# A change to a kernel

A Trainium2 kernel in raw Bass. Each change is traced through the code before it is run; then its result is given, and at the end why.

## The inputs

From the reference program:

~~~python
kernel_name = 'mk_gps_d4_gnn_r16_3df359'
~~~

The reference program's inputs, by name, type and shape:

~~~text
x: float32 [512, 768]
src: int32 [16384]
dst: int32 [16384]
L0_gnn_W1: float32 [768, 6144]
L0_gnn_a_src1: float32 [8, 768]
L0_gnn_a_dst1: float32 [8, 768]
L0_gnn_b1: float32 [6144]
L0_gnn_W2: float32 [6144, 768]
L0_gnn_a_src2: float32 [1, 768]
L0_gnn_a_dst2: float32 [1, 768]
L0_gnn_b2: float32 [768]
L0_mix_ln1_g: float32 [768]
L0_mix_ln1_b: float32 [768]
L0_mix_qkv_w: float32 [768, 2304]
L0_mix_qkv_b: float32 [2304]
L0_mix_w_orf: float32 [12, 64, 384]
L0_mix_proj_w: float32 [768, 768]
L0_mix_proj_b: float32 [768]
L0_mix_ln2_g: float32 [768]
L0_mix_ln2_b: float32 [768]
L0_mix_fc1_w: float32 [768, 3072]
L0_mix_fc1_b: float32 [3072]
L0_mix_fc2_w: float32 [3072, 768]
L0_mix_fc2_b: float32 [768]
L0_ffn_input_ids: int32 [1, 128]
L0_ffn_gate_w: float32 [768, 8]
L0_ffn_gate_bias: float32 [8]
L0_ffn_w1: float32 [8, 768, 192]
L0_ffn_w2: float32 [8, 192, 768]
L0_ffn_w3: float32 [8, 768, 192]
L0_ffn_w1s: float32 [768, 192]
L0_ffn_w2s: float32 [192, 768]
L0_ffn_w3s: float32 [768, 192]
L1_gnn_W1: float32 [768, 768]
L1_gnn_a_src1: float32 [8, 96]
L1_gnn_a_dst1: float32 [8, 96]
L1_gnn_b1: float32 [768]
L1_gnn_W2: float32 [768, 768]
L1_gnn_a_src2: float32 [1, 768]
L1_gnn_a_dst2: float32 [1, 768]
L1_gnn_b2: float32 [768]
L1_mix_ln_gamma: float32 [768]
L1_mix_ln_beta: float32 [768]
L1_mix_w_qkv: float32 [2304, 768]
L1_mix_w_proj: float32 [768, 768]
L1_mix_b_proj: float32 [768]
L1_ffn_fc1_w: float32 [192, 768]
L1_ffn_fc1_b: float32 [192]
L1_ffn_fc2_w: float32 [768, 192]
L1_ffn_fc2_b: float32 [768]
L1_ffn_gate_pair: float32 [6, 2, 768]
L1_ffn_atom_in_w: float32 [5, 192, 768]
L1_ffn_atom_in_b: float32 [5, 192]
L1_ffn_atom_out_w: float32 [5, 768, 192]
L1_ffn_atom_out_b: float32 [5, 768]
L1_ffn_balance_bias: float32 [6, 2]
L2_gnn_W: float32 [768, 768]
L2_gnn_b: float32 [768]
L2_mix_Wq: float32 [768, 768]
L2_mix_bq: float32 [768]
L2_mix_Wk: float32 [768, 768]
L2_mix_bk: float32 [768]
L2_mix_Wv: float32 [768, 768]
L2_mix_bv: float32 [768]
L2_mix_Wo: float32 [768, 768]
L2_mix_bo: float32 [768]
L2_ffn_shared_gate: float32 [768, 1536]
L2_ffn_shared_up: float32 [768, 1536]
L2_ffn_shared_down: float32 [1536, 768]
L2_ffn_routed_gate: float32 [3, 768, 1536]
L2_ffn_routed_up: float32 [3, 768, 1536]
L2_ffn_routed_down: float32 [3, 1536, 768]
L2_ffn_router_w: float32 [768, 3]
L2_ffn_routing_bias: float32 [3]
L3_gnn_W: float32 [768, 768]
L3_gnn_b: float32 [768]
L3_mix_qkv_w: float32 [768, 2304]
L3_mix_qkv_b: float32 [2304]
L3_mix_proj_w: float32 [768, 768]
L3_mix_proj_b: float32 [768]
L3_mix_fc1_w: float32 [768, 3072]
L3_mix_fc1_b: float32 [3072]
L3_mix_fc2_w: float32 [3072, 768]
L3_mix_fc2_b: float32 [768]
L3_mix_ln1_w: float32 [768]
L3_mix_ln1_b: float32 [768]
L3_mix_ln2_w: float32 [768]
L3_mix_ln2_b: float32 [768]
L3_ffn_router_w: float32 [768, 8]
L3_ffn_w1: float32 [8, 768, 192]
L3_ffn_b1: float32 [8, 192]
L3_ffn_w2: float32 [8, 192, 768]
L3_ffn_b2: float32 [8, 768]
~~~

## The kernel

This version passes the check below. Parts that the changes do not touch are left out, as marked.

~~~python
from contextlib import ExitStack, contextmanager
import concourse.bass as bass
import numpy as np
from concourse import mybir
F32 = mybir.dt.float32
F32R = mybir.dt.float32r
BF16 = mybir.dt.bfloat16
I32 = mybir.dt.int32
I16 = mybir.dt.int16
ALU = mybir.AluOpType
ACT = mybir.ActivationFunctionType
AX_X = mybir.AxisListType.X
P = 128
N = 512
D = 768
KC = D // P
NT = N // P
# ... lines 18 to 22 left out
GAT = 8
# ... lines 24 to 39 left out
COL = {}
# ... lines 41 to 45 left out
ROW_L0, ROW_L0B, ROW_L1, ROW_L1B, ROW_KV0, ROW_KV1, ROW_KV2, ROW_KV3, NROWS = 0, 8, 9, 10, 11, 12, 13, 14, 15
# ... lines 47 to 52 left out
        self.seen, self.i, self.per, self.pending = {}, None, {}, {}
    def due(self, sem, k=1):
        n = self.seen[sem.name] = self.seen.get(sem.name, 0) + k
        return n if self.i is None else self.i * self.per.get(sem.name, 0) + n
# ... lines 57 to 59 left out
    def step(self, ins):
        ins.then_inc(self.own, 1)
        self.eng.wait_ge(self.own, self.due(self.own))
# ... lines 63 to 66 left out
        before, held = dict(self.seen), dict(self.pending)
# ... lines 68 to 78 left out
LOOP_EVENTS = {
# ... lines 80 to 83 left out
    "experts0/act": {"dve_to_act": 6, "tile_for_act": 6, "bank_free_by_act0": 1, "bank_free_by_act1": 1,
        "bank_free_by_act2": 1, "bank_free_by_act3": 1, "bank_free_by_act4": 1, "bank_free_by_act5": 1},
# ... lines 86 to 88 left out
    "attention1/act": {"dve_to_act": 6, "tile_for_act": 2, "bank_free_by_act3": 1, "bank_free_by_act0": 1},
    "attention1/dve": {"dve_own": 2, "tile_for_dve": 10, "bank_free_by_dve0": 1, "bank_free_by_dve1": 2,
        "bank_free_by_dve2": 1, "bank_free_by_dve3": 1, "bank_free_by_dve4": 2, "bank_free_by_dve5": 1,
        "act_to_dve": 8, "bank_free_by_dve6": 1, "bank_free_by_dve7": 1},
# ... lines 93 to 103 left out
    "attention2/act": {"dve_to_act": 6, "tile_for_act": 2, "bank_free_by_act3": 1, "bank_free_by_act0": 1},
    "experts2/act": {"dve_to_act": 6, "tile_for_act": 6, "bank_free_by_act3": 1, "bank_free_by_act4": 1,
        "bank_free_by_act5": 1, "bank_free_by_act0": 1, "bank_free_by_act1": 1, "bank_free_by_act2": 1},
    "attention3/act": {"dve_to_act": 6, "tile_for_act": 2, "bank_free_by_act3": 1, "bank_free_by_act0": 1},
    "mlp3/act": {"tile_for_act": 6, "act_own": 6},
    "attention2/dve": {"dve_own": 2, "tile_for_dve": 10, "bank_free_by_dve0": 1, "bank_free_by_dve1": 2,
        "bank_free_by_dve2": 1, "bank_free_by_dve3": 1, "bank_free_by_dve4": 2, "bank_free_by_dve5": 1,
# ... lines 111 to 122 stand in the diff
    stretches = []
    for p in parts:
# ... lines 125 to 130 left out
    with ctx:
        def sb(name, shape, dt=F32, where=ctx):
            return where.enter_context(nc.sbuf_tensor(name, shape, dt))
        def sem(name):
            return ctx.enter_context(nc.semaphore(name))
# ... lines 136 to 139 left out
        acc = sb("acc", [P, KC, N])
        scr = sb("scr", [P, KC, N])
        with ExitStack() as s:
            aux_r = sb("aux_r", [P, 4, N], F32R, s)
        aux = sb("aux", [P, 4, N])
        with ExitStack() as s:
            A, B, H = ((sb(f"{n}_hi", [P, KC, N], F32R, s), sb(f"{n}_lo", [P, KC, N], F32R, s)) for n in "ABH")
        exp_02, head_f, exp_1 = ((sb(f"{n}_0", [P, KC, N]), sb(f"{n}_1", [P, KC, N])) for n in ("exp_02", "head_f", "exp_1"))
        with ExitStack() as s:
            x_n = sb("x_n", [P, NT, D], F32R, s)
        w1_ring = sb("w1_ring", [P, 4, D])
# ... lines 151 to 156 stand in the diff
        cols = sb("cols", [P, NCOL])
        small = sb("small", [P, KC, NSMALL])
# ... lines 159 to 164 left out
        ident = sb("ident", [P, P])
        ones = sb("ones", [P, P])
        ones_r = sb("ones_r", [P, P], F32R)
        ones_b = sb("ones_b", [P, 2], BF16)
        nv = sb("nv", [P, 16, NT])
# ... lines 170 to 213 left out
        ps = ctx.enter_context(nc.psum_tensor("ps", [P, 8, N], F32))
# ... lines 215 to 223 left out
        GAT_W1 = GAT * KC
# ... lines 225 to 229 left out
        def gat_w1(k):
            return w1_ring[:, k] if k < 4 else head_f[k - 4][:, :, :].rearrange("p k n -> p (k n)")[:, 0:D]
# ... lines 232 to 242 left out
        loaded, edges_in, rows_in, sel_in = (sem(n) for n in ("loaded", "edges_in", "rows_in", "sel_in"))
        orf_in = [sem(f"orf_in{b}") for b in range(2)]
        k2_made, q2_made = sem("k2_made"), sem("q2_made")
        setup_done = sem("setup_done")
        hot_made, hot_used = sem("hot_made"), sem("hot_used")
        pool_done = sem("pool_done")
        raw_in = [sem(f"raw_in{b}") for b in range(6)]
        w_high, w_split, w_used = sem("w_high"), sem("w_split"), sem("w_used")
        raw_used = sem("raw_used")
        tile_for = {"act": sem("tile_for_act"), "dve": sem("tile_for_dve")}
        bank_free = {r: [sem(f"bank_free_by_{r}{b}") for b in range(8)] for r in ("act", "dve")}
        act_to_dve, act_to_pe = sem("act_to_dve"), sem("act_to_pe")
        dve_to_act, dve_to_pe = sem("dve_to_act"), sem("dve_to_pe")
        rows_free, orf_free = sem("rows_free"), sem("orf_free")
        act_own, dve_own = sem("act_own"), sem("dve_own")
        stored = sem("stored")
# ... lines 259 to 264 stand in the diff
        logits_out, row_terms, row_sets = sem("logits_out"), sem("row_terms"), sem("row_sets")
        exps_merged, inv_made = sem("exps_merged"), sem("inv_made")
# ... lines 267 to 287 left out
        def _(pool):
            pool.memset(ident[:, :], 0.0).then_inc(pool_done, 1)
# ... lines 290 to 293 left out
            pool.memset(ones[:, :], 1.0).then_inc(setup_done, 1)
            pool.memset(ones_r[:, :].bitcast(F32), 1.0).then_inc(setup_done, 1)
            pool.memset(ones_b[:, :], 1.0).then_inc(setup_done, 1)
            pool.memset(nv[:, :, :], 0.0).then_inc(setup_done, 1)
# ... lines 298 to 313 left out
        def _(pe):
            S = Side(pe, "pe", None, LOOP_EVENTS)
            S.pending = {}
            def use(b):
                if S.pending.get(b):
                    reader = S.pending.pop(b)
                    pe.wait_ge(bank_free[reader][b], S.due(bank_free[reader][b]))
            def done(mm, b, reader):
                mm.then_inc(tile_for[reader], 1)
                S.pending[b] = reader
# ... lines 324 to 348 left out
            def mm3(o, wh, wl, xh, xl, first, last):
                mm = pe.matmul(o, wh, xh, start=first, stop=False, skip_group_check=True)
                if owed[0]:
                    mm.then_inc(w_used, owed[0])
                    owed[0] = 0
                pe.matmul(o, wh, xl, start=False, stop=False, skip_group_check=True)
                return pe.matmul(o, wl, xh, start=False, stop=last, skip_group_check=True)
            def tile_t(b, g, j, X, reader, chunks=range(KC), c0=0, c1=N, since=None, mid=None):
                use(b)
                for n, k in enumerate(chunks):
                    if since:
                        pe.wait_ge(dve_to_pe, since[k])
# ... lines 361 to 365 left out
            def chunks_due():
                return [S.due(dve_to_pe) for k in range(KC)]
            def turn_t(X, reader, since=None, last=True, staged=False, after=None, behind_chunk=None, halfway=None):
                if since:
                    blocks(3)
                    if staged:
                        pe.wait_ge(dve_to_pe, since[2])
                    for j in range(3):
                        use(j)
                    for k in range(KC):
                        pe.wait_ge(dve_to_pe, since[k])
# ... lines 377 to 385 left out
                for g in range(1 if since else 0, 2):
                    for j in range(3):
                        blocks()
                        tile_t(3 * g + j, g, j, X, reader, mid=(lambda: halfway(3 * g + j)) if halfway else None)
# ... lines 390 to 396 stand in the diff
                if since:
# ... lines 398 to 400 left out
                    for k in range(KC):
                        pe.wait_ge(dve_to_pe, since[k])
                        for m in range(NT):
                            c = slice(m * P, m * P + P)
                            mm = mm3(ps[:, m, 0:384].rearrange("p (j c) -> p j c", j=3), X[0][:, k, c], X[1][:, k, c],
# ... lines 406 to 411 stand in the diff
                for g in range(1 if since else 0, 2):
                    blocks(3)
                    for m in range(NT):
# ... lines 415 to 417 left out
                        c = slice(m * P, m * P + P)
# ... lines 419 to 447 stand in the diff
                    pe.wait_ge(act_to_pe, S.due(act_to_pe))
                    mm = pe.matmul(ps[:, 7], ones[:, :], aux[:, j % 4], start=j == 0, stop=j == KC - 1,
                                   skip_group_check=True)
                    if j < 2:
                        mm.then_inc(tile_for["act"], 1)
# ... lines 453 to 459 stand in the diff
                    pe.wait_ge(loaded, 64)
# ... lines 461 to 466 left out
                if e % 2 == 0 and 0 <= j < KC:
                    if j == 0:
                        use(7)
                    pe.wait_ge(act_to_pe, S.due(act_to_pe))
# ... lines 471 to 477 left out
            norm_src, normed = [x], [0] * KC
# ... lines 479 to 482 left out
            def gat_rows(g):
                if g == 0:
                    bcast(6, "dve")
                else:
                    bcast(2, "act")
                    bcast(3, "act", 1)
# ... lines 489 to 741 left out
            def transposes(src, reader, dst_tile_free=True):
                for j in range(KC):
                    use(j)
                    for m in range(NT):
                        mm = pe.transpose(ps[:, j, m * P:m * P + P], src(m, j), ident[:, :])
                    done(mm, j, reader)
# ... lines 748 to 776 left out
            def unpend():
                for b in list(S.pending):
                    use(b)
# ... lines 780 to 803 left out
            def gat_head_rows(h):
                pe.wait_ge(row_sets, h // 4 + 1)
                for r in range(2):
                    b = (6 if h % 2 else 2) + r
                    use(b)
                    if owed[0]:
                        pe.matmul(ps[0:2, b, 0:2], ones_b[:, :], ones_b[:, :], start=True, stop=True,
                                  skip_group_check=True).then_inc(w_used, owed[0])
# ... lines 812 to 828 left out
            def gat_product(h):
# ... lines 830 to 833 left out
                for m in range(NT):
                    for k in range(NT):
                        mm = pe.matmul(ps[:, b, m * P:m * P + C2], e_one[h % 4](k)[:, m * P:m * P + P],
                                       head_n[k // 2][:, k % 2, h], start=k == 0, stop=k == NT - 1, skip_group_check=True)
                done(mm, b, "dve")
# ... lines 839 to 847 stand in the diff
                norm_of(acc)
                for i in range(3):
                    turn_t(B, "act", None if i else normed, last=False)
# ... lines 851 to 876 left out
                gat_rows(0)
                gat_rows(1)
# ... lines 879 to 885 stand in the diff
                    blocks()
# ... lines 887 to 907 left out
            if part("mix1"):
                since = linear_attention(B, "attention1")
# ... lines 910 to 930 left out
            if part("gnn1"):
                def beside_features(t):
# ... lines 933 to 936 left out
                    if t == 5:
                        pe.wait_ge(act_to_pe, S.due(act_to_pe))
                    if t in (5, 6):
# ... lines 940 to 963 stand in the diff
                def class_gates():
                    pe.wait_ge(dve_to_pe, S.due(dve_to_pe))
# ... lines 966 to 970 left out
                for i in range(2 * KC):
# ... lines 972 to 976 left out
                    mm = pe.matmul(ps[0:8, 2 + h, 0:480], acc[:, k, 0:8], w[:, P:P + 480], start=k == 0, stop=k == KC - 1,
                                   skip_group_check=True)
# ... lines 979 to 997 left out
                for f in range(KC):
                    use(f)
                    for k in range(2):
                        if f == 0:
                            pe.wait_ge(act_to_pe, S.due(act_to_pe))
                        mm = pe.matmul(ps[:, f], raw_at(k)[:, f * P:f * P + P], scr[:, k], start=k == 0, stop=k == 1,
                                       skip_group_check=True)
# ... lines 1005 to 1009 left out
                for h in range(2):
                    use(h)
                    mm = pe.matmul(ps[0:8, h, 0:384], cls_w[:, :], atom_b[:, h * 384:h * 384 + 384], start=True, stop=False,
                                   skip_group_check=True)
# ... lines 1014 to 1033 left out
            if part("gnn2"):
                turn_n(A, "act", since=normed)
                graph_t("dve", True)
# ... lines 1037 to 1043 stand in the diff
            plain = norm_twice()
            if part("mix3"):
                turn_t(H, "dve", linear_attention(B, "attention3"))
            if part("gnn3"):
                def sums_of_acc(g, m):
# ... lines 1049 to 1056 left out
                    if g == 1 and m in (1, 3):
                        for j in range(4) if m == 1 else range(4, KC):
                            pe.wait_ge(act_to_pe, S.due(act_to_pe))
                            mm = pe.matmul(ps[:, 7], ones[:, :], aux[:, j % 4], start=j == 0, stop=j == KC - 1,
                                           skip_group_check=True)
# ... lines 1062 to 1065 left out
                turn_n(A, "act", mid=sums_of_acc, since=plain, last=False, freed_by="dve")
                graph_t("dve", True)
                normed[:] = chunks_due()
# ... lines 1069 to 1075 stand in the diff
                use(6)
                for m in range(NT):
# ... lines 1078 to 1081 left out
                for j in range(KC):
                    use(j)
                    for h in range(2):
                        bn = B[h][:, :, :].rearrange("p k n -> p (k n)").rearrange("p (m d) -> p m d", m=NT)
# ... lines 1086 to 1092 left out
                def slots_up(m):
                    use(m)
                    for c in range(3):
                        i = 3 * m + c
                        whole_block(turn + i // 6, i % 6)
                        for q in range(4):
                            e, k = (4 * c + q) // KC, (4 * c + q) % KC
                            if m == 0 and e == 0:
                                pe.wait_ge(act_to_pe, S.due(act_to_pe))
                            mm = pe.matmul(ps[64 * e:64 * e + 64, m, 0:FF], acc[:, k, m * P + 64 * e:m * P + 64 * e + 64],
                                           raw_at(i % 6)[:, q * FF:q * FF + FF], start=k == 0, stop=k == KC - 1,
                                           skip_group_check=True)
# ... lines 1105 to 1116 left out
                def slots_down(m):
                    banks = ((0, 1), (2, 3), (4, 5), (0, 1))[m]
                    pe.wait_ge(act_to_pe, S.due(act_to_pe))
# ... lines 1120 to 1165 left out
        def _(act):
# ... lines 1167 to 1169 left out
            def freed(ins, b):
                ins.then_inc(bank_free["act"][b], 1)
                act.wait_ge(bank_free["act"][b], S.due(bank_free["act"][b]))
            def mark(sem):
                marks[0] = (marks[0] + 1) % 7
                act.activation(junk[:, marks[0]:marks[0] + 1], ones[0:1, 0:1], ACT.Copy).then_inc(sem, 1)
            def load_rows(n):
                if not first_rows[0]:
                    act.wait_ge(rows_free, S.due(rows_free))
                first_rows[0] = False
                n = bass.ds(n, 1)
                act.dma_start(rows[:, :, :], t["rows"][n].rearrange("o a d -> (o a) d").partition_broadcast(P))\
                   .then_inc(rows_in, 16)
            def col(name, n=0):
                c = COL[name] + n
                return cols[:, c:c + 1] if isinstance(c, int) else cols[:, bass.ds(c, 1)]
# ... lines 1186 to 1188 left out
            def norm(src, dst, X, beta=None):
                for j in range(KC):
                    act.wait_ge(dve_to_act, S.due(dve_to_act))
                    if j >= 4:
                        act.wait_ge(tile_for["act"], S.due(tile_for["act"]))
                    act.activation(aux[:, j % 4], scr[:, j], ACT.Square).then_inc(act_to_pe, 1)
                act.wait_ge(dve_to_act, S.due(dve_to_act))
                act.activation(row[:, :], row[:, :], ACT.Sqrt).then_inc(act_to_dve, 1)
                if X:
                    for j in range(KC):
                        act.wait_ge(dve_to_act, S.due(dve_to_act))
                        bias = {"bias": col(beta, j)} if beta else {}
                        act.activation(X[0][:, j], dst[:, j], ACT.Identity, **bias).then_inc(act_to_dve, 1)
# ... lines 1202 to 1217 left out
            def features_n():
                sn = scr[:, :, :].rearrange("p k n -> p (k n)").rearrange("p (m d) -> p m d", m=NT)
                bn = B[0][:, :, :].rearrange("p k n -> p (k n)").rearrange("p (m d) -> p m d", m=NT)
                for g in range(2):
                    for m in range(NT):
                        c = slice(384 * g, 384 * g + 384)
                        b = (4 * g + m) % 6
                        act.wait_ge(tile_for["act"], S.due(tile_for["act"]))
                        freed(act.copy(sn[:, m, c], ps[:, b, 0:384]), b)
                        act.copy(bn[:, m, c], sn[:, m, c]).then_inc(act_to_dve, 1)
# ... lines 1228 to 1320 left out
            def gat_scaled(h):
                accn = acc[:, :, :].rearrange("p k n -> p (k n)").rearrange("p (m d) -> p m d", m=NT)
                act.wait_ge(inv_made, h + 1)
                for m in range(NT):
                    ins = act.activation(accn[:, m, h * C1:h * C1 + C1], ps[:, h % 2, m * P:m * P + C1], ACT.Identity,
                                         scale=gat_inv[:, h % 2, m:m + 1])
                freed(ins, h % 2)
# ... lines 1328 to 1421 left out
            def experts(what, n):
                with S.loop(what, n) as i:
                    gated_high(KC)
            def gated_high(chunks):
                for j in range(chunks):
                    act.wait_ge(tile_for["act"], S.due(tile_for["act"]))
                    freed(act.activation(scr[:, j], ps[:, j], ACT.Silu), j)
                for j in range(chunks):
                    high(H[0][:, j], scr[:, j])
# ... lines 1431 to 1445 left out
            if "mix0" in parts:
# ... lines 1447 to 1466 left out
                bn = B[0][:, :, :].rearrange("p k n -> p (k n)").rearrange("p (m d) -> p m d", m=NT)
                for m in range(NT):
                    act.wait_ge(dve_to_act, S.due(dve_to_act))
                    act.copy(bn[:, m], an[:, m]).then_inc(act_to_dve, 1)
                edge_weights()
            if "ffn0" in parts:
# ... lines 1473 to 1479 left out
                act.activation(gate_s[:, 2], gate_s[:, 1], ACT.Exp, scale=-1.0).then_inc(act_to_dve, 1)
                act.wait_ge(dve_to_act, S.due(dve_to_act))
                S.step(act.activation(gate_s[:, 4], gate_s[:, 3], ACT.Ln))
                mark(act_to_dve)
# ... lines 1484 to 1492 stand in the diff
                load_rows(ROW_KV1)
                linear_attention("attention1", "zero")
            if "gnn1" in parts:
# ... lines 1496 to 1508 left out
                gat_scaled(0)
# ... lines 1510 to 1526 stand in the diff
                act.dma_start(route[:, :], t["route"]).then_inc(sel_in, 16)
                act.wait_ge(dve_to_act, S.due(dve_to_act))
                act.activation(row[:, :], row[:, :], ACT.Sqrt).then_inc(act_to_dve, 1)
# ... lines 1530 to 1532 left out
                act.activation(rt[:, 3, 0:6], rt[:, 2, 0:6], ACT.Exp).then_inc(act_to_dve, 1)
# ... lines 1534 to 1540 left out
            def spread_high():
                for m in range(NT):
                    act.copy(e_hi[:, m], spread[:, m]).then_inc(act_to_dve, 1)
# ... lines 1544 to 1551 left out
            if "ffn2" in parts:
                norm(x, acc, A)
                act.wait_ge(dve_to_act, S.due(dve_to_act))
                act.activation(gate_s[:, 2, :, 0:3], gate_s[:, 1, :, 0:3], ACT.Exp, scale=-1.0).then_inc(act_to_dve, 1)
# ... lines 1556 to 1561 left out
            if "gnn3" in parts:
                spread_high()
                def nodes_of(g, tiles):
                    for m in tiles:
                        act.wait_ge(tile_for["act"], S.due(tile_for["act"]))
                        act.copy(bn[:, m, 384 * g:384 * g + 384], ps[:, (4 * g + m) % 6, 0:384]).then_inc(act_to_dve, 1)
# ... lines 1568 to 1637 left out
        def _(dve):
# ... lines 1639 to 1642 left out
            def freed(ins, b):
                ins.then_inc(bank_free["dve"][b], 1)
                dve.wait_ge(bank_free["dve"][b], S.due(bank_free["dve"][b]))
            def mark(sem):
                marks[0] = (marks[0] + 1) % 7
                dve.memset(junk[:, 8 + marks[0]:9 + marks[0]], 0.0).then_inc(sem, 1)
            def col(name, n=0):
                c = COL[name] + n
                return cols[:, c:c + 1] if isinstance(c, int) else cols[:, bass.ds(c, 1)]
# ... lines 1652 to 1658 left out
            def norm(src, dst, X, eps, gamma=None, beta=None):
                centred(src)
                scaled(dst, X, eps, gamma, beta)
# ... lines 1662 to 1763 left out
            def features_n(whole=None, marked=False):
                for g in range(2):
                    for m in range(NT):
                        c = slice(384 * g, 384 * g + 384)
                        dve.wait_ge(act_to_dve, S.due(act_to_dve))
                        if g == 1 and whole:
                            whole(m)
                        ins = dve.tensor_tensor(bn[1][:, m, c], sn[:, m, c], bn[0][:, m, c], ALU.subtract)
                    if marked:
                        ins.then_inc(dve_to_pe, 1)
                return ins
            def terms(src, m):
                if m == 0:
                    dve.wait_ge(rows_in, S.due(rows_in, 16))
                spare = edge_w[0][:, :, :].rearrange("p m n -> p (m n)")
                for r in range(2):
                    ins = dve.tensor_tensor_reduce(spare[:, r * D:r * D + D], src[:, m], rows[:, r], 1.0, 0.0, ALU.mult, ALU.add,
                                                   nv[:, r, m:m + 1])
                S.step(ins)
                if m == NT - 1:
                    mark(rows_free)
# ... lines 1785 to 1787 left out
            def source_row(u=0):
                diagonals(nv[:, 8 * u], 2 * u)
# ... lines 1790 to 1874 left out
            def head_low(m):
                if m != NT - 2:
                    dve.wait_ge(exps_made, S.due(exps_made))
                dve.tensor_tensor(e_lo[:, m], scr[:, m], e_hi[:, m], ALU.subtract).then_inc(e_split, 1)
# ... lines 1879 to 1886 left out
            def aggregated():
                for s in range(KC + 1):
                    if s < KC:
                        dve.wait_ge(tile_for["dve"], S.due(tile_for["dve"]))
                        dve.tensor_tensor(ps[:, s], ps[:, s], row[:, :], ALU.mult).then_inc(dve_to_act, 1)
# ... lines 1892 to 1915 left out
            def add_n(g, tiles=range(NT)):
                for m in tiles:
                    b = (4 * g + m) % 6
# ... lines 1919 to 1926 stand in the diff
                                                       op0=ALU.add, op1=ALU.add)
                    else:
                        ins = dve.tensor_tensor(dst[:, j], ps[:, j], dst[:, j], ALU.add)
                    freed(ins, j)
# ... lines 1931 to 1952 left out
            def patches(j):
# ... lines 1954 to 1964 stand in the diff
                def values(group):
                    for m in range(NT):
# ... lines 1967 to 1993 left out
                def out_low(c):
                    dve.wait_ge(act_to_dve, S.due(act_to_dve))
                    dve.tensor_tensor(H[1][:, c], aux[:, 3], H[0][:, c], ALU.subtract).then_inc(dve_to_pe, 1)
# ... lines 1997 to 1999 left out
                dve.wait_ge(rows_in, S.due(rows_in, 16))
# ... lines 2001 to 2026 left out
            def linear_attention(what, eps):
# ... lines 2028 to 2032 left out
                dve.wait_ge(rows_in, S.due(rows_in, 16))
                with S.loop(what, 3) as i:
# ... lines 2035 to 2066 left out
                    for g in range(2):
                        dve.wait_ge(act_to_dve, S.due(act_to_dve))
                        f = bass.ds(2 * i + g, 1)
                        dve.tensor_tensor(H[1][:, f].rearrange("p o n -> p (o n)"), aux[:, 2 + g],
                                          H[0][:, f].rearrange("p o n -> p (o n)"), ALU.subtract).then_inc(dve_to_pe, 1)
                mark(rows_free)
            def gelu_mlp(what, bias):
                for j in range(KC):
                    ins = dve.scalar_tensor_tensor(out=x[:, j], in0=acc[:, j], scalar=col(bias, j), in1=x[:, j],
                                                   op0=ALU.add, op1=ALU.add)
                S.step(ins)
# ... lines 2078 to 2084 stand in the diff
                        dve.tensor_copy(sel_now[:, 0:P], sel[:, bass.ds(i * P, P)]).then_inc(dve_to_pe, 1)
                    if not per_chunk:
# ... lines 2087 to 2090 left out
                    for j in range(KC):
                        if per_chunk:
                            clamped(j, j, limit)
                        else:
                            dve.wait_ge(tile_for["dve"], S.due(tile_for["dve"]))
                            freed(dve.tensor_tensor(scr[:, j], scr[:, j], ps[:, j], ALU.mult), j)
                            dve.tensor_tensor(scr[:, j], scr[:, j], row[:, :], ALU.mult).then_inc(dve_to_act, 1)
                        if j >= 1:
                            low(H, j - 1, scr[:, j - 1])
# ... lines 2100 to 2106 stand in the diff
                else:
                    with S.loop(what, n) as i:
                        expert(i)
            def gat_vectors(blocks):
                for k in blocks:
                    if k == 0:
                        dve.wait_ge(rows_in, S.due(rows_in, 16))
                    dve.wait_ge(w1_in[k] if k < 4 else gat_w1_in[k - 4], (w1_loads(k) + 1) * 16 if k < 4 else 16)
                    for r in range(2):
                        product = flat[:, r * D:r * D + D]
                        S.step(dve.tensor_tensor(product, gat_w1(k), rows[:, r], ALU.mult))
                        ins = dve.tensor_reduce(u_all[:, k, r * GAT:r * GAT + GAT], product.rearrange("p (h c) -> p h c", h=GAT),
                                                AX_X, ALU.add)
                        if r == 0:
                            S.step(ins)
                    ins.then_inc(w1_free, 1)
# ... lines 2123 to 2128 stand in the diff
                freed(dve.tensor_copy(row[0:16, :], ps[0:16, 6]), 6)
                mark(logits_out)
# ... lines 2131 to 2168 left out
            def gat_inverse(h):
                inv = gat_inv[:, h % 2]
                dve.wait_ge(tile_for["dve"], S.due(tile_for["dve"]))
                S.step(dve.tensor_scalar(inv, ps[:, h % 2, :].rearrange("p (m c) -> p m c", m=NT)[:, :, C1], 1e-16, None, ALU.add))
                dve.reciprocal(inv, inv).then_inc(inv_made, 1)
# ... lines 2174 to 2302 left out
            if "ffn0" in parts:
# ... lines 2304 to 2313 left out
                dve.wait_ge(act_to_dve, S.due(act_to_dve))
                for m in range(NT):
# ... lines 2316 to 2322 stand in the diff
                S.step(dve.tensor_tensor(gat_sel[0:16], ones[0:16, :].unsqueeze(1).to_broadcast([16, GAT, P]),
                                         ident[0:16, 0:GAT].unsqueeze(2).to_broadcast([16, GAT, P]), ALU.mult))
                for j in range(2):
# ... lines 2326 to 2332 stand in the diff
                for v in head_n:
                    dve.memset(v[:, :, :, C1:C2], 1.0)
# ... lines 2335 to 2348 left out
            if "gnn1" in parts:
# ... lines 2350 to 2352 left out
                gat_targets(1, 4)
                for h in range(GAT):
# ... lines 2355 to 2368 stand in the diff
                gat_sum("L1_gnn_b2")
            if "ffn1" in parts:
# ... lines 2371 to 2412 left out
                bias = COL["L1_ffn_in_b"] + 2
# ... lines 2414 to 2441 left out
            if "gnn2" in parts:
                spread_low()
                features_n(marked=True)
# ... lines 2445 to 2451 stand in the diff
                router_logits(3)
# ... lines 2453 to 2542 left out
    shape = list(a.shape)
    shape[axis] = n - a.shape[axis]
# ... lines 2545 to 2576 left out
        w1, w2 = v["L0_gnn_W1"], v["L0_gnn_W2"]
# ... lines 2578 to 2642 left out
def lay_out(v, parts):
# ... lines 2644 to 2650 left out
    rows = np.zeros((NROWS, 2, D), np.float32)
    rows[0:8, 0], rows[0:8, 1] = v["L0_gnn_a_src1"], v["L0_gnn_a_dst1"]
    rows[ROW_L0B, 0], rows[ROW_L0B, 1] = v["L0_gnn_a_src2"][0], v["L0_gnn_a_dst2"][0]
    rows[ROW_L1, 0], rows[ROW_L1, 1] = v["L1_gnn_a_src1"].reshape(D), v["L1_gnn_a_dst1"].reshape(D)
    rows[ROW_L1B, 0], rows[ROW_L1B, 1] = v["L1_gnn_a_src2"][0], v["L1_gnn_a_dst2"][0]
    rows[ROW_KV0] = v["L0_mix_qkv_b"].reshape(3, D)[1:]
    rows[ROW_KV2, 0], rows[ROW_KV2, 1] = v["L2_mix_bk"], v["L2_mix_bv"]
    rows[ROW_KV3] = v["L3_mix_qkv_b"].reshape(3, D)[1:]
# ... lines 2659 to 2662 left out
    made = {
        "x": t_layout(v["x"].T),
        "src": v["src"].reshape(P, EC),
# ... lines 2666 to 2672 stand in the diff
        "vecs": vecs,
        "orf": v["L0_mix_w_orf"].reshape(KC, 2, HD, ORF).transpose(0, 2, 1, 3).reshape(KC, HD, 2 * ORF),
# ... lines 2675 to 2694 left out
~~~

## The check

Each version is built for the chip and then run in the instruction-level simulator with its race detector on. The run must end, and the outputs must be finite and agree with the reference within bounds. A version can fail by a data race, a semaphore race, a deadlock, NaN or inf, wrong values, a read of memory that it has not written, or a refusal by the build. The simulator fills memory that was never written with NaN and refuses most reads of bytes that still belong to an earlier tile. The race detector takes semaphore waits and drains, with what follows from them, as order. Queue order serves between TensorE's matmuls and transposes, except in the row-tile case below; on another engine it does not order a compute instruction's write after an earlier compute instruction's read, whatever the distance. It also counts as data races, when nothing orders them, two engines on one PSUM bank and 32-partition quadrant, reads included; two matmuls from different row tiles of one tiling mode into one bank and quadrant; and two Pool instructions in which different Q7 cores both read or both write the same 16 partitions, the cores being counted from each operand's start partition. A wait on an engine's compute instruction covers its earlier compute instructions. Most reads of SBUF or PSUM bytes last written under another tensor's name are refused, padding included.

## Change 1, to the kernel above

~~~diff
--- before.py
+++ after.py
@@ -111,12 +111,12 @@
         "act_to_dve": 8, "bank_free_by_dve6": 1, "bank_free_by_dve7": 1},
     "experts2/dve": {"tile_for_dve": 13, "bank_free_by_dve0": 2, "bank_free_by_dve1": 2, "bank_free_by_dve2": 2,
         "bank_free_by_dve3": 2, "bank_free_by_dve4": 2, "bank_free_by_dve5": 2, "act_to_dve": 6,
-        "bank_free_by_dve6": 1},
+        "bank_free_by_dve6": 1, "dve_own": 3},
     "attention3/dve": {"dve_own": 2, "tile_for_dve": 10, "bank_free_by_dve0": 1, "bank_free_by_dve1": 2,
         "bank_free_by_dve2": 1, "bank_free_by_dve3": 1, "bank_free_by_dve4": 2, "bank_free_by_dve5": 1,
         "act_to_dve": 8, "bank_free_by_dve6": 1, "bank_free_by_dve7": 1},
     "mlp3/dve": {"tile_for_dve": 6, "bank_free_by_dve0": 1, "bank_free_by_dve1": 1, "bank_free_by_dve2": 1,
-        "bank_free_by_dve3": 1, "bank_free_by_dve4": 1, "bank_free_by_dve5": 1, "act_to_dve": 6},
+        "bank_free_by_dve3": 1, "bank_free_by_dve4": 1, "bank_free_by_dve5": 1, "act_to_dve": 6, "dve_own": 3},
 }
 def build(nc, t, out, only=None, LOOP_EVENTS={}):
     parts = [p for p in TURNS if only is None or p in only]
@@ -151,6 +151,9 @@
         u_all = sb("u_all", [P, KC, 2 * GAT])
         u_hi = sb("u_hi", [P, KC, 2 * GAT], F32R)
         u_lo = sb("u_lo", [P, KC, 2 * GAT], F32R)
+        u2_all = sb("u2_all", [P, KC, 2])
+        u2_hi = sb("u2_hi", [P, KC, 2], F32R)
+        u2_lo = sb("u2_lo", [P, KC, 2], F32R)
         ident_r = sb("ident_r", [P, P], F32R)
         row = sb("row", [P, N])
         rows = sb("rows", [P, 2, D])
@@ -259,6 +262,7 @@
         w1_in = [sem(f"w1_in{b}") for b in range(W1_RING)]
         u_rows_in = [sem(f"u_rows_in{b}") for b in range(2)]
         gat_w1_in = [sem(f"gat_w1_in{b}") for b in range(2)]
+        u2_in, u2_split = sem("u2_in"), sem("u2_split")
         w1_free, u_high, u_split = sem("w1_free"), sem("u_high"), sem("u_split")
         nodes_made, diag_made = sem("nodes_made"), sem("diag_made")
         exps_made, e_raw, e_split = sem("exps_made"), sem("e_raw"), sem("e_split")
@@ -390,7 +394,7 @@
                         blocks_used(1, last and g == 1 and j == 2)
                         if after:
                             after(3 * g + j)
-            def turn_n(X, reader, mid=None, since=None, last=True, freed_by=None):
+            def turn_n(X, reader, mid=None, since=None, last=True, freed_by=None, per_chunk=None, inside=None):
                 def tile_done(mm, b):
                     done(mm, b, reader)
                     S.pending[b] = freed_by or reader
@@ -406,6 +410,8 @@
                                      w_hi[:, 0, :, k], w_lo[:, 0, :, k], k == 0, k == KC - 1)
                             if k == KC - 1:
                                 tile_done(mm, m)
+                        if per_chunk:
+                            per_chunk(k)
                     if mid:
                         mid(0, NT - 1)
                     blocks_used(3, False)
@@ -419,29 +425,34 @@
                         for k in range(KC):
                             mm3_ = mm3(o, X[0][:, k, c], X[1][:, k, c], w_hi[:, g, :, k], w_lo[:, g, :, k],
                                        k == 0, k == KC - 1)
+                            if inside:
+                                inside(m, k)
                         tile_done(mm3_, b)
                         if mid:
                             mid(g, m)
                     blocks_used(3, last and g == 1)
-            def graph_t(reader, halves=False):
+            def graph_t(reader, halves=False, second=False):
                 hn = [B[h][:, :, :].rearrange("p k n -> p (k n)").rearrange("p (m d) -> p m d", m=NT) for h in range(2)]
                 for j in range(KC):
-                    if halves and j % 3 == 0:
+                    if halves and j % 3 == 0 or second and j == 3:
                         pe.wait_ge(dve_to_pe, S.due(dve_to_pe))
                     use(j)
                     for m in range(NT):
                         mm = mm3(ps[:, j], hn[0][:, m, j * P:j * P + P], hn[1][:, m, j * P:j * P + P],
                                  e_hi[:, m], e_lo[:, m], m == 0, m == NT - 1)
                     done(mm, j, reader)
-            def norm(since=None):
+            def norm(since=None, summed=False):
                 use(6)
-                for j in range(KC):
+                if summed:
+                    pe.wait_ge(bank_free["dve"][4], S.seen.get(bank_free["dve"][4].name, 0) + 1)
+                    pe.matmul(ps[:, 6], ones[:, :], scr[:, 5], start=True, stop=False, skip_group_check=True)
+                for j in range(4 if summed else 0, KC):
                     if since:
                         pe.wait_ge(dve_to_pe, since[j])
                     elif j in S.pending:
                         pe.wait_ge(bank_free["dve"][j], S.seen.get(bank_free["dve"][j].name, 0) + 1)
-                    mm = pe.matmul(ps[:, 6], ones[:, :], norm_src[0][:, j], start=j == 0, stop=j == KC - 1,
-                                   skip_group_check=True)
+                    mm = pe.matmul(ps[:, 6], ones[:, :], norm_src[0][:, j], start=j == 0 and not summed,
+                                   stop=j == KC - 1, skip_group_check=True)
                 done(mm, 6, "dve")
                 use(7)
                 for j in range(KC):
@@ -453,7 +464,7 @@
                 done(mm, 7, "dve")
                 normed[:] = chunks_due()
             def norm_twice():
-                norm()
+                norm(summed=True)
                 return chunks_due()
             def first_norm(e):
                 if e == 10:
@@ -839,9 +850,9 @@
                 S.pending[b] = "act"
             def part(p):
                 return p in parts
-            def norm_of(src, since=None):
+            def norm_of(src, since=None, summed=False):
                 norm_src[0] = src
-                norm(since)
+                norm(since, summed)
             ran = lambda p: p in parts
             if part("mix0"):
                 turn_t(H, "dve", performer(B))
@@ -879,7 +890,7 @@
                 gat_den()
                 graph_t("dve")
             if part("ffn0"):
-                norm_of(x)
+                norm_of(x, summed=True)
                 router_t(A, R0, 8)
                 experts(A, "experts0", 2, True)
                 for j in range(2):
@@ -940,24 +951,53 @@
                         gat_product(t - 5)
                         gat_head_rows(t - 1)
                 gat_features(beside_features)
+                acc_n = acc[:, :, :].rearrange("p k n -> p (k n)").rearrange("p (m d) -> p m d", m=NT)
+                def turned(chunks):
+                    pe.wait_ge(act_to_pe, S.due(act_to_pe))
+                    for j in chunks:
+                        b = 4 + j % 2
+                        use(b)
+                        for m in range(NT):
+                            mm = pe.transpose(ps[:, b, m * P:m * P + P], acc_n[:, m, j * P:j * P + P], ident[:, :])
+                        done(mm, b, "act")
                 for h in range(2, GAT):
                     if h == 4:
                         pe.wait_ge(act_to_pe, S.due(act_to_pe))
                     gat_product(h)
                     if h < 4:
                         gat_head_rows(h + 4)
-                unpend()
-                pe.wait_ge(act_to_pe, S.due(act_to_pe))
-                acc_n = acc[:, :, :].rearrange("p k n -> p (k n)").rearrange("p (m d) -> p m d", m=NT)
-                transposes(lambda m, j: acc_n[:, m, j * P:j * P + P], "act")
-                turn_n(H, "act", since=chunks_due())
-                gat_rows(0)
-                gat_rows(1)
+                    if h >= 5:
+                        turned(((0, 1), (2,), (3,))[h - 5])
+                turned((4,))
+                turned((5,))
+                def out_logits(k):
+                    if k == 0:
+                        pe.wait_ge(u2_split, 1)
+                        use(6)
+                    mm = mm3(ps[0:2, 6], u2_hi[:, k], u2_lo[:, k], H[0][:, k], H[1][:, k], k == 0, k == KC - 1)
+                    if k == KC - 1:
+                        done(mm, 6, "dve")
+                def out_rows(m, k):
+                    if (m, k) == (0, 2):
+                        pe.wait_ge(dve_to_pe, S.due(dve_to_pe))
+                        use(7)
+                        for n in range(NT):
+                            mm = pe.transpose(ps[:, 7, n * 2:n * 2 + 2], row[0:2, n * P:n * P + P], ident[0:2, 0:2])
+                        done(mm, 7, "dve")
+                        use(6)
+                        done(pe.matmul(ps[:, 6], ident[0:2, 0:1].to_broadcast([2, P]), row[0:2, :], start=True, stop=True), 6, "dve")
+                    if (m, k) == (1, KC - 1):
+                        pe.wait_ge(dve_to_pe, S.due(dve_to_pe))
+                def out_targets(g, m):
+                    if (g, m) == (1, 1):
+                        gat_rows(1)
+                turn_n(H, "act", mid=out_targets, since=chunks_due(), last=False, freed_by="dve", per_chunk=out_logits,
+                       inside=out_rows)
                 gat_den()
-                graph_t("dve")
+                graph_t("dve", second=True)
             if part("ffn1"):
                 counts_made = S.due(dve_to_pe)
-                norm_of(x)
+                norm_of(x, summed=True)
                 unpend()
                 pe.wait_ge(dve_to_pe, counts_made)
                 degrees()
@@ -1037,7 +1077,7 @@
             if part("mix2"):
                 turn_t(H, "dve", linear_attention(A, "attention2"))
             if part("ffn2"):
-                norm_of(x)
+                norm_of(x, summed=True)
                 router_t(A, R2, 3)
                 experts(A, "experts2", 8, False)
             norm_src[0] = x
@@ -1069,7 +1109,7 @@
             if part("mlp3"):
                 gelu_mlp(A, "mlp3")
             if part("ffn3"):
-                norm_of(x)
+                norm_of(x, summed=True)
                 router_t(A, R3, 8)
                 to_nodes(acc)
                 pe.wait_ge(dve_to_pe, S.due(dve_to_pe))
@@ -1484,9 +1524,13 @@
                 act.wait_ge(dve_to_act, S.due(dve_to_act))
                 act.activation(gate_s[:, 6], gate_s[:, 5], ACT.Sqrt).then_inc(act_to_dve, 1)
                 act.dma_start(sel[0:16, :], t["sel0"]).then_inc(sel_in, 16)
-                experts("experts0", 2)
+                gated_high(KC)
                 act.wait_ge(w1_free, GAT_W1 + 1 + KC)
                 act.copy(u_hi[:, :, :], u_all[:, :, :]).then_inc(u_high, 1)
+                load_rows(ROW_L1B)
+                for k in range(KC):
+                    act.dma_start(gat_w1(k), t["w1"][GAT_W1 + KC + k]).then_inc(u2_in, 16)
+                gated_high(KC)
                 gated_high(2)
             norm_twice("L1_mix_ln_beta")
             if "mix1" in parts:
@@ -1510,17 +1554,51 @@
                 gat_exps(5)
                 gat_feature(7)
                 mark(act_to_pe)
+                merged = [S.due(dve_to_act) for j in range(KC)]
+                def elu_parts(j):
+                    q, b = 2 * (j % 2), 4 + j % 2
+                    if j >= 2:
+                        act.wait_ge(dve_to_act, merged[j - 2])
+                    act.wait_ge(tile_for["act"], S.due(tile_for["act"]))
+                    act.activation(aux[:, q], ps[:, b], ACT.Exp, bias=col("L1_gnn_b1", j))
+                    freed(act.activation(aux[:, q + 1], ps[:, b], ACT.Relu, bias=col("L1_gnn_b1", j)), b)
+                    mark(act_to_dve)
+                def elu_high(j):
+                    act.wait_ge(dve_to_act, merged[j])
+                    act.activation(H[0][:, j], scr[:, j], ACT.Identity, bias=-1.0).then_inc(act_to_dve, 1)
                 for h in range(1, 3):
                     gat_scaled(h)
                     gat_exps(h + 5)
-                for h in range(3, GAT):
-                    gat_scaled(h)
                 mark(act_to_pe)
-                head_output(lambda j: col("L1_gnn_b1", j), True)
-                load_rows(ROW_L1B)
-                act.wait_ge(dve_to_act, S.due(dve_to_act))
-                features_n()
+                gat_scaled(3)
+                mark(act_to_pe)
+                gat_scaled(4)
+                elu_parts(0)
+                elu_parts(1)
+                gat_scaled(5)
+                mark(act_to_pe)
+                elu_parts(2)
+                gat_scaled(6)
+                mark(act_to_pe)
+                gat_scaled(7)
+                mark(act_to_pe)
+                for j in range(3):
+                    elu_high(j)
+                elu_parts(3)
+                elu_parts(4)
+                elu_high(3)
+                elu_parts(5)
+                elu_high(4)
+                elu_high(5)
+                def nodes_of(g, tiles):
+                    bn = B[0][:, :, :].rearrange("p k n -> p (k n)").rearrange("p (m d) -> p m d", m=NT)
+                    for m in tiles:
+                        act.wait_ge(tile_for["act"], S.due(tile_for["act"]))
+                        act.copy(bn[:, m, 384 * g:384 * g + 384], ps[:, (4 * g + m) % 6, 0:384]).then_inc(act_to_dve, 1)
+                nodes_of(0, range(NT))
+                nodes_of(1, range(2))
                 edge_weights()
+                nodes_of(1, range(2, NT))
             if "ffn1" in parts:
                 norm(x, acc, None)
                 act.dma_start(atom_b[:, :], t["atom_b"]).then_inc(sel_in, 16)
@@ -1919,8 +1997,10 @@
                     c = slice(384 * g, 384 * g + 384)
                     dve.wait_ge(tile_for["dve"], S.due(tile_for["dve"]))
                     freed(dve.tensor_tensor(accn[:, m, c], ps[:, b, 0:384], accn[:, m, c], ALU.add), b)
-            def add_t(dst, bias=None, tiles=range(KC)):
+            def add_t(dst, bias=None, tiles=range(KC), summed=False):
                 for j in tiles:
+                    if summed:
+                        sum_of_x(j)
                     dve.wait_ge(tile_for["dve"], S.due(tile_for["dve"]))
                     if bias:
                         ins = dve.scalar_tensor_tensor(out=dst[:, j], in0=ps[:, j], scalar=col(bias, j), in1=dst[:, j],
@@ -1954,11 +2034,15 @@
                 dve.wait_ge(tile_for["dve"], S.due(tile_for["dve"]))
                 freed(dve.scalar_tensor_tensor(out=x[:, j, NCLS:N], in0=ps[:, j, NCLS:N], scalar=col("L1_ffn_fc2_b", j),
                                                in1=x[:, j, NCLS:N], op0=ALU.add, op1=ALU.add), j)
+            def sum_of_x(j):
+                if 2 <= j < 5:
+                    S.step(dve.tensor_tensor(scr[:, 5], x[:, 0] if j == 2 else scr[:, 5], x[:, j - 1], ALU.add))
             def gat_sum(bias):
                 for j in range(KC):
+                    sum_of_x(j)
                     dve.wait_ge(tile_for["dve"], S.due(tile_for["dve"]))
-                    S.step(dve.tensor_tensor(scr[:, j], ps[:, j], row[:, :], ALU.mult))
-                    freed(dve.scalar_tensor_tensor(out=x[:, j], in0=scr[:, j], scalar=col(bias, j), in1=x[:, j],
+                    S.step(dve.tensor_tensor(scr[:, j % 4], ps[:, j], row[:, :], ALU.mult))
+                    freed(dve.scalar_tensor_tensor(out=x[:, j], in0=scr[:, j % 4], scalar=col(bias, j), in1=x[:, j],
                                                    op0=ALU.add, op1=ALU.add), j)
             def performer():
                 scale = HD ** -0.25
@@ -2078,7 +2162,7 @@
                 with S.loop(what, 4) as i:
                     for j in range(KC):
                         low(H, j, ps[:, j])
-                    add_t(x)
+                    add_t(x, summed=what == "mlp3")
             def experts(what, n, limit, per_chunk, beside=None):
                 def expert(i):
                     dve.tensor_copy(sel_now[:, :], sel[:, bass.ds(i * D, D)]).then_inc(dve_to_pe, 1) if per_chunk else \
@@ -2100,7 +2184,7 @@
                     low(H, KC - 1, scr[:, KC - 1])
                     if beside:
                         beside(2 * i + 1)
-                    add_t(x)
+                    add_t(x, summed=not beside)
                 if beside:
                     for i in range(n):
                         expert(i)
@@ -2123,6 +2207,17 @@
                     dve.wait_ge(w1_free, GAT_W1 + 2 + k)
                 if KC - 1 in blocks:
                     mark(rows_free)
+            def out_vectors():
+                dve.wait_ge(rows_in, S.due(rows_in, 16))
+                dve.wait_ge(u2_in, KC * 16)
+                for k in range(KC):
+                    for r in range(2):
+                        ins = dve.tensor_tensor_reduce(flat[:, r * D:r * D + D], gat_w1(k), rows[:, r], 1.0, 0.0, ALU.mult, ALU.add,
+                                                       u2_all[:, k, r:r + 1])
+                    S.step(ins)
+                S.step(dve.tensor_copy(u2_hi[:, :, :], u2_all[:, :, :]))
+                dve.tensor_tensor(u2_lo[:, :, :], u2_all[:, :, :], u2_hi[:, :, :], ALU.subtract).then_inc(u2_split, 1)
+                mark(rows_free)
             most, total, top, src_02 = (gat_v[:, n] for n in range(4))
             def gat_logits():
                 dve.wait_ge(tile_for["dve"], S.due(tile_for["dve"]))
@@ -2316,7 +2411,7 @@
                     ins = dve.tensor_tensor(gate_s[:, 10, m], gate_s[:, 6, m], vecs[:, V_GATE:V_GATE + 8], ALU.add)
                 S.step(ins)
                 combine(8, gate_s[:, 6], gate_s[:, 10], lambda: gat_vectors(range(3)))
-                experts("experts0", 2, 10.0, True, lambda n: gat_vectors(range(3, KC)) if n == 1 else None)
+                experts("experts0", 2, 10.0, True, lambda n: gat_vectors(range(3, KC)) if n == 1 else out_vectors() if n == 3 else None)
                 dve.tensor_copy(sel_now[:, 0:2 * P], sel[:, 2 * D:2 * D + 2 * P]).then_inc(dve_to_pe, 1)
                 dve.wait_ge(u_high, S.due(u_high))
                 dve.tensor_tensor(u_lo[:, :, :], u_all[:, :, :], u_hi[:, :, :], ALU.subtract).then_inc(u_split, 1)
@@ -2326,7 +2421,7 @@
                     clamped(j, j, 10.0)
                 for j in range(2):
                     low(H, j, scr[:, j])
-                add_t(x)
+                add_t(x, summed=True)
             norm_twice(x, 1e-5, 1e-5, "L1_mix_ln_gamma", "L1_mix_ln_beta")
             if "mix1" in parts:
                 linear_attention("attention1", 1e-6)
@@ -2355,14 +2450,46 @@
                     gat_weights(h)
                     if h >= 3:
                         gat_inverse(h - 3)
-                for h in range(GAT - 3, GAT):
-                    gat_inverse(h)
-                head_output(True)
-                mark(dve_to_act)
-                features_n(lambda m: terms(sn, m))
-                source_row()
+                def elu_merged(j):
+                    q = 2 * (j % 2)
+                    dve.wait_ge(act_to_dve, S.due(act_to_dve))
+                    dve.scalar_tensor_tensor(out=scr[:, j], in0=aux[:, q], scalar=1.0, in1=aux[:, q + 1], op0=ALU.min,
+                                             op1=ALU.add).then_inc(dve_to_act, 1)
+                def elu_low(j):
+                    dve.wait_ge(act_to_dve, S.due(act_to_dve))
+                    dve.scalar_tensor_tensor(out=H[1][:, j], in0=scr[:, j], scalar=-1.0, in1=H[0][:, j], op0=ALU.add,
+                                             op1=ALU.subtract).then_inc(dve_to_pe, 1)
+                def nodes_of(g, tiles):
+                    for m in tiles:
+                        c, b = slice(384 * g, 384 * g + 384), (4 * g + m) % 6
+                        dve.wait_ge(act_to_dve, S.due(act_to_dve))
+                        freed(dve.tensor_tensor(bn[1][:, m, c], ps[:, b, 0:384], bn[0][:, m, c], ALU.subtract), b)
+                gat_inverse(5)
+                elu_merged(0)
+                elu_merged(1)
+                gat_inverse(6)
+                elu_merged(2)
+                gat_inverse(7)
+                for j in range(3):
+                    elu_low(j)
+                elu_merged(3)
+                elu_merged(4)
+                elu_low(3)
+                elu_merged(5)
+                elu_low(4)
+                elu_low(5)
+                dve.wait_ge(tile_for["dve"], S.due(tile_for["dve"]))
+                freed(dve.tensor_copy(row[0:2, :], ps[0:2, 6]), 6)
+                mark(dve_to_pe)
+                nodes_of(0, range(NT))
+                mark(dve_to_pe)
+                dve.wait_ge(tile_for["dve"], S.due(tile_for["dve"]))
+                freed(dve.tensor_copy(nv[:, 0:2, :], ps[:, 7, 0:8].rearrange("p (m r) -> p r m", r=2)), 7)
                 target_rows()
+                nodes_of(1, range(2))
                 edge_weights()
+                nodes_of(1, range(2, NT))
+                mark(dve_to_pe)
                 inverse_sums()
                 if "ffn1" in parts:
                     loop_counts()
@@ -2445,7 +2572,7 @@
                 add_t(x, "L2_gnn_b")
             if "mix2" in parts:
                 linear_attention("attention2", 0.0)
-                add_t(x, "L2_mix_bo")
+                add_t(x, "L2_mix_bo", summed=True)
             if "ffn2" in parts:
                 norm(x, acc, A, 1e-5)
                 numbers()
@@ -2666,7 +2793,7 @@
         "dst": v["dst"].reshape(P, EC),
         "stream": weight_stream(v, parts),
         "w1": np.concatenate([v["L0_gnn_W1"].reshape(KC, P, GAT, D).transpose(2, 0, 1, 3).reshape(GAT * KC, P, D),
-                              v["L1_gnn_W1"].reshape(KC, P, D)]),
+                              v["L1_gnn_W1"].reshape(KC, P, D), v["L1_gnn_W2"].reshape(KC, P, D)]),
         "cols": column_table(v),
         "small": t_layout(small),
         "rows": rows,
~~~

### Trace

1. Hunks in order.
   - LOOP_EVENTS: `dve_own: 3` for experts2 and mlp3.
   - Tiles `u2_all/hi/lo`, 48 B per partition each; semaphores `u2_in`, `u2_split`.
   - PE `turn_n` gains `per_chunk` and `inside`; `graph_t` gains `second`; `norm` gains `summed`, reading `scr[:, 5]`.
   - PE gnn1: `turned` on banks 4/5, `out_logits` on bank 6, `out_rows` on banks 7 and 6, `out_targets`.
   - ACT ffn0: loop unrolled, `load_rows(ROW_L1B)` and six DMAs into `gat_w1(k)`. ACT gnn1: `elu_parts`, `elu_high`, `nodes_of`.
   - DVE: `sum_of_x`, `gat_sum` on `scr[:, j % 4]`, `out_vectors`, `elu_merged`, `elu_low`, `nodes_of`.
   - Host: `w1` gains six blocks.

2. Does the partial sum reach PE complete? `sum_of_x` gives scr5 = x0+x1 at j=2, +x2 at j=3, +x3 at j=4, each stepped. x1, x2, x3 have each passed `freed`, which waits. PE waits for the next `bank_free["dve"][4]`, raised after j=4's sum, then adds chunks 4 and 5. All six chunks are counted once.

3. Does every `summed` norm have a producer? ffn0 and ffn1 follow `gat_sum`; the norm after ffn0 follows `add_t(x, summed=True)`; ffn2 follows the L2_mix_bo add; the norm before mix3 follows experts2, where `summed=not beside` is true; ffn3 follows mlp3. The norm feeding mix0 goes by `first_norm`, whose body is mostly left out.

4. Loop counts: j=2,3,4 step once each, three `dve_own` per trip, equal to both constants. In experts2, can scr5 be overwritten under a reader? `low(H, 5, scr5)` raises `dve_to_pe`; the down matmuls need it; `add_t` waits for tiles 0 and 1 before the first sum. The next Silu into scr5 needs PE's tile, itself behind `use(5)`. That closes both directions.

5. `gat_sum` with j % 4: j=4 rewrites scr0, last read at j=0 by an instruction whose `freed` was awaited. No hazard.

6. ffn0 loads. ACT waits `w1_free >= GAT_W1 + 1 + KC`; DVE's last value for k=5 is GAT_W1+2+5, the same number. All reads of `gat_w1` are then over. `load_rows` takes the `rows_free` mark of `gat_vectors`; `out_vectors` takes `rows_in` and marks again for ROW_KV1. The old load in gnn1 went together with `terms`, so the counts balance. Six DMAs share `u2_in`, but the wait is for 96, the full total, as the Trainium skill asks when it says only the full increment means all data landed.

7. Could that block? DVE's n=1 call follows the first trip's lows, which need only ACT's first `gated_high`. The n=3 call needs DMAs that ACT issued before its second `gated_high`. No cycle. head_f sits on the bytes of B (freed ExitStack, same sizes), read under head_f and rewritten as B only in the later norm. `u2_split` gates PE.

8. `turned` against `acc`. C1 is 96. Chunks 0,1 need columns to 255: head 2 ends at 287. Chunk 2 needs head 3; chunk 3 (to 511) head 5; chunk 4 (to 639) head 6; chunk 5 head 7. ACT marks stand after heads 2, 3, 5, 6, 7: five marks for five waits, with the earlier mark left for `h == 4`.

9. Is there a cycle in gnn1? Product 5 needs bank 1 from `gat_scaled(3)`; then tiles 0,1. Product 6 needs scaled(4), issued before `elu_parts(0)`. Chunk 2 needs bank 4 from `elu_parts(0)`. Product 7 needs scaled(5), before `elu_parts(2)`. DVE runs inverse 5, merged 0, 1, inverse 6, merged 2, inverse 7; every predecessor is available. `gat_inv` slots are rewritten only after products 5, 6, 7, which follow the scaled reads.

10. `act_to_dve` order: parts 0,1,2, high 0,1,2, parts 3,4, high 3, parts 5, high 4,5. DVE consumes merged/low in exactly that order. The `aux` pairs alternate, guarded by `merged[j - 2]`. The `merged` numbers are reserved before `gat_exps(6)` and `(7)`; whether that left-out body waits on `dve_to_act` is not shown.

11. Early overwrites: the first aux write is after scaled(4), which needs inverse 4, which follows `gat_weights(7)`. H is written only after scaled(7), so after product 7. The values: min(exp z,1)+relu z−1 is ELU. Whether `e_one` touches scr cannot be seen.

12. PE `dve_to_pe`, in the printed lines: six chunk numbers, the row mark at (0,2), the g=0 node mark at (1,5), the last mark at `graph_t` j=3. In the printed lines DVE emits six lows, mark, mark, mark in that order. Columns below 384 serve j=0..2; the rest is covered by the third mark. Left-out waits in `gat_den` are not visible.

13. Tile order for ACT: four g=0 tiles, banks 4 and 5, broadcasts 2 and 3, banks 0 and 1. ACT takes `nodes_of(0)`, `nodes_of(1, range(2))`, `edge_weights`, then the last two. For DVE: logits, bank 7, bank 6, matching copy, nv copy and `target_rows`. Bank reads by ACT and DVE are chained by `act_to_dve`.

14. Rows: the transpose gives [P,2] per n, rearranged into nv[:, r, m], as `terms` laid it out. `ident[0:2, 0:1]` broadcast selects row 0, the source row, the old `source_row()` choice. Two-partition fp32 operands start at partition 0. Operands are legal as far as the pages state.

15. Does `edge_weights` overwrite H while PE still reads it for m=2,3? The scratch scr is safe, since tiles follow `since[5]`. The allocation of `e_hi`/`e_lo` is left out; if they lay on H this would race. The printed lines show no such aliasing. `bias=-1.0` as an immediate is what the Trainium skill allows for ACTIVATE; the builder's handling is unseen.

16. Weighing: no printed line gives a fault. The riskiest new access is `edge_weights` moved ahead of the last two node tiles. Its tile order and scr reuse close by `since[5]` and the bcast position; the place of `e_hi` stays open. The forecast is a pass.

Verdict before the run: it passes the check (chance of passing: 70 in 100).

### Result

The version passed the check. It also gave the right result on a Trainium2 chip.

## Why change 1 passed

A near version failed with a data race:

~~~text
RaceCondition: Single-core race (core 0)
WRITE(aux) without proper synchronization with prior op WRITE(aux) which is DVE instruction #1467, but this WRITE is only synchronized with DVE instructions through #1464.
Prior Instruction I-18987 : DVE TENSOR_TENSOR_REDUCE wait:S[u2_in]>=96 out=[dt.float32@aux_set:[[2048, 128], [1, 768]], dt.float32@u2_all_set:[[12, 128], [1, 1]]] in=[dt.float32@w1_ring_set:[[3072, 128], [1, 768]], dt.float32@rows_set:[[1536, 128], [1, 768]], 0, 1] isa_opcode=174 verify=True op_name=TENSOR_TENSOR_REDUCE rd1_en=True subdim=0 shape=CustomDveShape.TTSS imm2=0.0 row=1 perf_max=0 stateful=False 
[cut]
~~~

From that version to this one:

~~~diff
--- before.py
+++ after.py
@@ -2215,5 +2215,5 @@
                         ins = dve.tensor_tensor_reduce(flat[:, r * D:r * D + D], gat_w1(k), rows[:, r], 1.0, 0.0, ALU.mult, ALU.add,
                                                        u2_all[:, k, r:r + 1])
-                S.step(ins)
+                    S.step(ins)
                 S.step(dve.tensor_copy(u2_hi[:, :, :], u2_all[:, :, :]))
                 dve.tensor_tensor(u2_lo[:, :, :], u2_all[:, :, :], u2_hi[:, :, :], ALU.subtract).then_inc(u2_split, 1)
~~~

In `out_vectors`, twelve `tensor_tensor_reduce` instructions (six k, two r) write discarded products to the scratch `flat`. The message shows that scratch as `aux`. Within one k the two products use elements 0 to 767 and 768 to 1535, so they are disjoint. The next k rewrites both ranges. `S.step(ins)` inside the k loop increments DVE's own semaphore and waits for it. A wait on an engine's compute instruction covers its earlier compute instructions, so both writes are ordered before the next pair.

The near version stepped only once, after all six k. Its prior instruction waits on `S[u2_in]>=96`, writes 768 floats of `aux` and reads `w1_ring`: the k=0, r=0 product. The reported write is ordered only through #1464, not #1467. The message does not print it; likely it is the k=1, r=0 product. The deciding rule is the check's: semaphore waits and drains order two DVE writes, while queue order does not. The moved `S.step(ins)` is the only line that differs.

The products in `flat` are never read in `out_vectors`, and each `u2_all[:, k, r:r + 1]` is its own cell. Whether the near version would harm a chip run was not run.

The trace in hindsight. The forecast was right, but no step examined the place where the near version broke. Steps 6 and 7 checked `out_vectors` for its loads, semaphores and blocking, and omitted the repeated writes to `flat`; the per-k `S.step(ins)` closes them. Step 16 named the moved `edge_weights` as riskiest, while the shown race was in this scratch.

The recounted numbers hold: GAT_W1+7 on both sides of `w1_free`, 96 for six DMAs, five marks for five `turned` waits, three steps per loop trip. 

Steps 3, 10, 11, 12 and 15 left doubts on lines not printed: `first_norm`, `gat_exps`, `e_one`, `gat_den` and the place of `e_hi`. The pass shows that none of them breaks the check.

To carry over. When an added loop writes throwaway results into a shared scratch on VectorE, check that a semaphore wait or an explicit drain stands between two trips that rewrite the same bytes, even if nobody reads them. Check also that the writes inside one trip are disjoint.
